# A change to a kernel

A Trainium2 kernel in raw Bass. Each change is traced through the code before it is run; then its result is given, and at the end why.

## The inputs

The reference program's inputs, by name, type and shape:

~~~text
x: float32 [2, 256, 128]
ctx_1024: float32 [2, 512, 128]
L0_xattn_sa_ln_g: float32 [128]
L0_xattn_sa_ln_b: float32 [128]
L0_xattn_sa_in_w: float32 [384, 128]
L0_xattn_sa_in_b: float32 [384]
L0_xattn_sa_out_w: float32 [128, 128]
L0_xattn_sa_out_b: float32 [128]
L0_xattn_ca_q_ln_g: float32 [128]
L0_xattn_ca_q_ln_b: float32 [128]
L0_xattn_ca_kv_ln_g: float32 [128]
L0_xattn_ca_kv_ln_b: float32 [128]
L0_xattn_ca_in_w: float32 [384, 128]
L0_xattn_ca_in_b: float32 [384]
L0_xattn_ca_out_w: float32 [128, 128]
L0_xattn_ca_out_b: float32 [128]
L0_xattn_moe_ln_g: float32 [128]
L0_xattn_moe_ln_b: float32 [128]
L0_xattn_router_w: float32 [8, 128]
L0_xattn_router_b: float32 [8]
L0_xattn_e_fc1_w: float32 [8, 512, 128]
L0_xattn_e_fc1_b: float32 [8, 512]
L0_xattn_e_fc2_w: float32 [8, 128, 512]
L0_xattn_e_fc2_b: float32 [8, 128]
~~~

## The kernel

This version passes the check below.

~~~python
from contextlib import ExitStack
import numpy as np
import concourse.bass as bass
from concourse import mybir
F32 = mybir.dt.float32
F32R = mybir.dt.float32r
BF16 = mybir.dt.bfloat16
ALU = mybir.AluOpType
ACT = mybir.ActivationFunctionType
AXX = mybir.AxisListType.X
D, H, E, DFF, B = 128, 16, 8, 512, 2
DH = D // H
L, S = 256, 512
EPS = 1e-5
SCALE = DH ** -0.5
NC1 = DFF // D
QT = L // 128
NP_TILES = 16
SLOTS = 9
ONES_PAIR = float(np.array([0x3F803F80], np.uint32).view(np.float32)[0])
MAXROW = SLOTS * DH
(SA_G, SA_B, CQ_G, CQ_B, CKV_G, CKV_B, MOE_G, MOE_B, SA_BQ, SA_BK, CA_BQ, CA_BK, FC1_B) = range(13)
NCOLS = FC1_B + E * NC1
SQ, SK, SV, SO, CQ, CK, CV, CO = range(8)
SA_BV, SA_BO, CA_BV, CA_BO = range(4)
PASS1 = (0, 8, 16, 24, 40, 48, 56, 64)
PASS2 = (15, 23, 31, 39, 52, 60, 68, 76)
CTX = ((2, 5, 6, 8, 10), (26, 28, 30, 32, 34))
OUT = (10, 11, 12, 14, 15, 16)
OUT_LATE = (10, 11, 12, 13, 13, 14, 15, 15, 16, 17)
S1_BANKS, S2_BANKS = 2, 3
N_STEPS = PASS2[7] + 10
def nbk(u):
    return 1 if u < 4 else 2
BASE = [0, 8, 16, 24, 32, 48, 64, 80, 96]
AFTER = {t: [] for t in range(-1, N_STEPS + 17)}
AFTER[-1] = [("xT", 0), ("qk", 0), ("xT", 1), ("qk", 1), ("v", 0), ("v", 1)]
for _u in range(8):
    AFTER[PASS1[_u] + 8].append(("m", _u))
for _b in range(B):
    for _t, _x in zip(CTX[_b], ("cs", "cn", "cT", "ck", "cv")):
        AFTER[_t].append((_x, _b))
for _u in range(8):
    for _t, _x in (zip(OUT, ("oT", "aT", "op", "yn", "yT", "cq")) if _u < 4 else
                   zip(OUT_LATE, ("oT", "aT", "op", "wn", "wT", "rt", "ex", "rg", "gT", "b2"))):
        AFTER[PASS2[_u] + _t].append((_x, _u))
for _n in range(E * B):
    AFTER[N_STEPS + _n].append(("e", _n))
MISC = {x: n for n, x in enumerate(
    x for t in AFTER for x in AFTER[t] if x[0] not in ("cs", "cn", "yn", "wn", "ex", "rg", "e"))}
SPLITS = [x for x in MISC if x[0] in ("qk", "ck", "cq")]
PARTS = [sum(2 if x[0] == "qk" else 1 for x in SPLITS[:j]) for j in range(len(SPLITS) + 1)]
NORMS = [("x", 0), ("x", 1)] + [
    {"cs": ("c", x[1]), "op": ("y" if x[1] < 4 else "w", x[1] % 4)}[x[0]]
    for t in AFTER for x in AFTER[t] if x[0] in ("cs", "op")]
NORM_TILES = {"x": QT, "c": S // 128, "y": 1, "w": 1}
def pass1_at(t):
    return next(((u, t - PASS1[u]) for u in range(8) if 0 <= t - PASS1[u] < 8), None)
def pass2_at(t):
    return next(((u, t - PASS2[u]) for u in range(8) if 0 <= t - PASS2[u] < 8), None)
def av_at(t):
    return next(((u, g) for u in range(8) for g in range(4) if t == PASS2[u] + 2 * g + 3), None)
def xattn_moe(nc, x, ctx_in, attn_w, cols, rows, rb, w1, w2, rw, b2, ident, tri, out):
    with ExitStack() as stack:
        def sb(name, shape, dt=F32):
            return stack.enter_context(nc.sbuf_tensor(name, shape, dt))
        def ps(name, shape, dt=F32):
            return stack.enter_context(nc.psum_tensor(name, shape, dt))
        def sem(name):
            return stack.enter_context(nc.semaphore(name))
        x_sb = sb("x_sb", [128, B * QT, D])
        c_sb = sb("c_sb", [128, B * 4, D])
        aw = sb("aw", [128, 8, D])
        col = sb("col", [128, NCOLS])
        row = sb("row", [128, 4, D])
        rb_bc = sb("rb_bc", [128, E])
        w1_sb = sb("w1_sb", [128, 2, NC1, D])
        w1_hi = sb("w1_hi", [128, E, NC1, D], F32R)
        w1_lo = sb("w1_lo", [128, E, NC1, D], F32R)
        w2_sb = sb("w2_sb", [128, E, NC1, D])
        rw_sb = sb("rw_sb", [128, E])
        b2_sb = sb("b2_sb", [E, D])
        idf = sb("idf", [128, 128])
        idb = sb("idb", [128, 128], BF16)
        tri_sb = sb("tri_sb", [128, E, E])
        stats = sb("stats", [128, 4, 6])
        mv = sb("mv", [128, len(NORMS), 4, 2])
        veps = sb("veps", [128, len(NORMS), 4])
        rstd = sb("rstd", [128, len(NORMS), 4])
        mhalf = sb("mhalf", [128, 4])
        z_lat = sb("z_lat", [128, B * QT, D])
        zx = zy = z_lat
        zc = c_sb
        xT = sb("xT", [128, B, L])
        cT = sb("cT", [128, B, S])
        yT = wT = xT
        wT_hi = sb("wT_hi", [128, B, L], F32R)
        wT_lo = sb("wT_lo", [128, B, L], F32R)
        v_self = sb("v_self", [128, B, 2, H, DH + 1])
        v_cross = sb("v_cross", [128, B, 4, H, DH + 1])
        part_q = sb("part_q", [128, 2 * B, 3, 128], BF16)
        part_k = sb("part_k", [128, B, 3, S], BF16)
        part_ks, part_kc = part_k[:, :, :, 0:L], part_k
        rest = sb("rest", [128, 512])
        q_op = sb("q_op", [128, 4, H, 128], BF16)
        k_self = sb("k_self", [128, B, H, L], BF16)
        k_cross = sb("k_cross", [128, B, H, S], BF16)
        negmax = sb("negmax", [128, 2, H])
        negmax_parts = sb("negmax_parts", [128, 2, 2, H], BF16)
        negmaxT = sb("negmaxT", [2 * H, 2, 128], BF16)
        probs = sb("probs", [128, NP_TILES, 512])
        av_sb = sb("av_sb", [128, 4, 128])
        rsum = sb("rsum", [128, H])
        attn = sb("attn", [128, D])
        attnT = sb("attnT", [128, 128])
        res = sb("res", [128, B * QT, D])
        x1 = sb("x1", [128, B * QT, D])
        res2 = res
        x2 = x1
        lg = sb("lg", [128, E])
        top = sb("top", [128, 1])
        above = sb("above", [128, E, E])
        ties = sb("ties", [128, E, E])
        rank = sb("rank", [128, E])
        shifted = sb("shifted", [128, E])
        ex = sb("ex", [128, E])
        den = sb("den", [128, 1])
        gates = sb("gates", [128, 2 * B, E])
        gatesT = sb("gatesT", [E, 2 * B, 128])
        warm = sb("warm", [128, 1])
        acc = x1
        s1 = ps("s1", [128, S1_BANKS, 512])
        s2 = ps("s2", [128, S2_BANKS, 512])
        avp = ps("avp", [128, 512])
        misc = ps("misc", [128, 2, 512])
        score_banks = [s1[:, k, :] for k in range(S1_BANKS)] + [s2[:, k, :] for k in range(S2_BANKS)]
        fc1_ring, fc2_ring = score_banks[0:4], [avp[:, :], score_banks[4]]
        scr_q = nc.dram_tensor("scr_q", [8, 3, D, 128], BF16, kind="Internal").ap()
        scr_ks = nc.dram_tensor("scr_ks", [B, 3, D, L], BF16, kind="Internal").ap()
        scr_kc = nc.dram_tensor("scr_kc", [B, 3, D, S], BF16, kind="Internal").ap()
        ld_x = [sem(f"ld_x{b}") for b in range(B)]
        ld_c = [sem(f"ld_c{b}") for b in range(B)]
        ld_aw, ld_aw2, ld_col, ld_row, ld_rb = sem("ld_aw"), sem("ld_aw2"), sem("ld_col"), sem("ld_row"), sem("ld_rb")
        ld_w1 = [sem(f"ld_w1_{e}") for e in range(E)]
        ld_w2, ld_rw, ld_b2 = sem("ld_w2"), sem("ld_rw"), sem("ld_b2")
        w1_hi_ready, w1_ready, wT_ready = sem("w1_hi_ready"), sem("w1_ready"), sem("wT_ready")
        ld_id, ld_tri = sem("ld_id"), sem("ld_tri")
        idb_ready, mhalf_ready, v_ones, av_zero = sem("idb_ready"), sem("mhalf_ready"), sem("v_ones"), sem("av_zero")
        q_wiped = [sem(f"q_wiped{u}") for u in range(4)]
        k_wiped = [sem(f"k_wiped{k}") for k in range(4)]
        var_ready, rstd_ready = sem("var_ready"), sem("rstd_ready")
        z_ready = {n: sem(f"z{n[0]}{n[1]}") for n in NORMS}
        misc_full = [sem(f"misc_full{k}") for k in range(2)]
        misc_read = [sem(f"misc_read{k}") for k in range(2)]
        hi_ready, parts_ready = sem("hi_ready"), sem("parts_ready")
        q_stored = [sem(f"q_stored{k}") for k in range(len(SPLITS))]
        k_stored = [sem(f"k_stored{k}") for k in range(len(SPLITS))]
        q_ready = [sem(f"q_ready{u}") for u in range(8)]
        k_ready = [sem(f"k_ready{k}") for k in range(4)]
        s1_full, s1_read = sem("s1_full"), sem("s1_read")
        negmax_ready = sem("negmax_ready")
        max_rows = [sem(f"max_rows{u}") for u in range(8)]
        s2_full, probs_ready = sem("s2_full"), sem("probs_ready")
        av_full, av_read = sem("av_full"), sem("av_read")
        res_ready, res2_ready = sem("res_ready"), sem("res2_ready")
        shifted_ready, ex_ready, gates_ready = sem("shifted_ready"), sem("ex_ready"), sem("gates_ready")
        fc1_full, gelu_ready, fc2_full, acc_step = sem("fc1_full"), sem("gelu_ready"), sem("fc2_full"), sem("acc_step")
        stored = sem("stored")
        dve_own = sem("dve_own")
        def bank(item):
            return MISC[item] % 2
        def wait_full(eng, item):
            eng.wait_ge(misc_full[bank(item)], MISC[item] // 2 + 1)
        def wait_free(eng, item):
            if MISC[item] // 2 > 0:
                eng.wait_ge(misc_read[bank(item)], MISC[item] // 2)
        def wait_read(eng, item):
            eng.wait_ge(misc_read[bank(item)], MISC[item] // 2 + 1)
        def parts_of(item):
            kind, idx = item
            tiles = lambda m: m[:, 0:L].rearrange("p (t c) -> p t c", c=128)
            if kind == "qk":
                return [(lambda m: m[:, L:2 * L], lambda t: part_ks[:, idx, t, :], SA_BK),
                        (tiles, lambda t: part_q[:, QT * idx:QT * (idx + 1), t, :], SA_BQ)]
            if kind == "ck":
                return [(lambda m: m[:, 0:S], lambda t: part_kc[:, idx, t, :], CA_BK)]
            return [(lambda m: m[:, 0:128], lambda t: part_q[:, idx, t, :], CA_BQ)]
        block = stack.enter_context(nc.Block())
        @block.sync
        def _(sp):
            tok = x.rearrange("(t p) d -> p t d", p=128)
            ctok = ctx_in.rearrange("(t p) d -> p t d", p=128)
            for b in range(B):
                sp.dma_start(x_sb[:, QT * b:QT * (b + 1), :], tok[:, QT * b:QT * (b + 1), :]).then_inc(ld_x[b], 16)
                if b == 0:
                    sp.dma_start(idf[:, :], ident).then_inc(ld_id, 16)
                    sp.dma_start(col[:, :], cols).then_inc(ld_col, 16)
                    sp.dma_start(aw[:, 0:4, :], attn_w[:, 0:4, :]).then_inc(ld_aw, 16)
            sp.dma_start(c_sb[:, 0:4, :], ctok[:, 0:4, :]).then_inc(ld_c[0], 16)
            sp.dma_start(row[:, :, :], rows.unsqueeze(0).broadcast_to([128, 4, D])).then_inc(ld_row, 16)
            sp.dma_start(aw[:, 4:8, :], attn_w[:, 4:8, :]).then_inc(ld_aw2, 16)
            experts_asked = 0
            for j, item in enumerate(SPLITS):
                kind, idx = item
                units = [QT * idx, QT * idx + 1] if kind == "qk" else [4 + idx] if kind == "cq" else []
                keys = {"qk": (scr_ks, part_ks, k_self, 0), "ck": (scr_kc, part_kc, k_cross, 2)}.get(kind)
                if keys:
                    scr, part, op, base = keys
                    sp.wait_ge(parts_ready, PARTS[j] + 1)
                    sp.dma_start(scr[idx].rearrange("t p c -> p t c"), part[:, idx]).then_inc(k_stored[j], 16)
                if units:
                    first = units[0]
                    sp.wait_ge(parts_ready, PARTS[j + 1])
                    sp.dma_start(scr_q[first:first + len(units)].rearrange("u t p c -> p u t c"),
                                 part_q[:, first % 4:first % 4 + len(units)]).then_inc(q_stored[j], 16)
                if keys:
                    sp.wait_ge(k_stored[j], 16)
                    sp.wait_ge(k_wiped[base + idx], 1)
                    for t in range(3):
                        src = scr[idx, t].rearrange("(d h) c -> d (h c)", d=DH)
                        sp.dma_start(op[3 * DH * t:3 * DH * (t + 1), idx],
                                     src.unsqueeze(0).broadcast_to([3, DH, src.shape[-1]])
                                     ).then_inc(k_ready[base + idx], 16)
                for u in units:
                    sp.wait_ge(q_stored[j], 16)
                    sp.wait_ge(q_wiped[u % 4], 1)
                    src = scr_q[u].rearrange("t (d h) c -> (t d) (h c)", d=DH)
                    sp.dma_start(q_op[0:MAXROW, u % 4], src.unsqueeze(0).broadcast_to([3, 3 * DH, H * 128])
                                 ).then_inc(q_ready[u], 16)
                if kind == "ck" and idx == 0:
                    sp.dma_start(c_sb[:, 4:8, :], ctok[:, 4:8, :]).then_inc(ld_c[1], 16)
                    sp.dma_start(rb_bc[:, :], rb.unsqueeze(0).broadcast_to([128, E])).then_inc(ld_rb, 16)
                    sp.dma_start(tri_sb[:, :, :], tri).then_inc(ld_tri, 16)
                    sp.dma_start(rw_sb[:, :], rw).then_inc(ld_rw, 16)
                    sp.dma_start(b2_sb[:, :], b2).then_inc(ld_b2, 16)
                if kind == "cq":
                    for e in range(2 * idx, 2 * idx + 2):
                        if e >= 2:
                            sp.wait_ge(w1_ready, e - 1)
                        sp.dma_start(w1_sb[:, e % 2], w1[:, e]).then_inc(ld_w1[e], 16)
                        sp.dma_start(w2_sb[:, e], w2[:, e]).then_inc(ld_w2, 16)
            out_t = out.rearrange("(t p) d -> p t d", p=128)
            for b in range(B):
                sp.wait_ge(acc_step, E * (b + 1))
                sp.dma_start(out_t[:, QT * b:QT * (b + 1), :], acc[:, QT * b:QT * (b + 1), :]).then_inc(stored, 16)
            sp.wait_ge(stored, 16 * B)
        @block.gpsimd
        def _(pool):
            def power(n):
                w = NORM_TILES[NORMS[n][0]]
                pool.wait_ge(var_ready, n + 1)
                nc.gpsimd.tensor_tensor(rstd[:, n, 0:w], veps[:, n, 0:w], mhalf[:, 0:w], ALU.pow).then_inc(rstd_ready, 1)
            def cut_w1(e):
                pool.wait_ge(ld_w1[e], 16)
                nc.gpsimd.tensor_scalar(w1_hi[:, e], w1_sb[:, e % 2], 1.0, 1.0, ALU.mult, ALU.mult).then_inc(w1_hi_ready, 1)
                pool.wait_ge(w1_hi_ready, e + 1)
                nc.gpsimd.tensor_tensor(w1_lo[:, e], w1_sb[:, e % 2], w1_hi[:, e].bitcast(F32), ALU.subtract).then_inc(w1_ready, 1)
            def wipe_q(u):
                nc.gpsimd.memset(q_op[:, u].bitcast(F32), 0.0).then_inc(q_wiped[u], 1)
            def wipe_k(blk):
                k = k_self[:, blk] if blk < 2 else k_cross[:, blk - 2]
                nc.gpsimd.memset(k.bitcast(F32), ONES_PAIR).then_inc(k_wiped[blk], 1)
            nc.gpsimd.memset(mhalf[:, :], -0.5).then_inc(mhalf_ready, 1)
            wipe_k(0)
            pool.wait_ge(mhalf_ready, 1)
            power(0)
            power(1)
            wipe_q(1)
            nc.gpsimd.memset(v_self[:], 1.0).then_inc(v_ones, 1)
            wipe_k(1)
            wipe_q(2)
            wipe_q(3)
            nc.gpsimd.memset(v_cross[:], 1.0).then_inc(v_ones, 1)
            wipe_k(2)
            pool.wait_ge(ld_row, 16)
            for b in range(B):
                pool.wait_ge(ld_x[b], 16)
            for t in range(B * QT):
                last = nc.gpsimd.tensor_tensor(res[:, t, :], x_sb[:, t, :], row[:, SA_BO, :], ALU.add)
            last.then_inc(res_ready, 1)
            power(2)
            wipe_k(3)
            for n in range(3, len(NORMS)):
                name, idx = NORMS[n]
                power(n)
                if name == "y":
                    wait_read(pool, ("op", idx))
                    nc.gpsimd.tensor_tensor(res2[:, idx, :], x1[:, idx, :], row[:, CA_BO, :], ALU.add).then_inc(res2_ready, 1)
                    if idx:
                        cut_w1(2 * idx - 2)
                        cut_w1(2 * idx - 1)
                    if idx == 3:
                        cut_w1(6)
                        cut_w1(7)
        @block.scalar
        def _(act):
            def identity(dst, src, bias, scale=1.0):
                return nc.scalar.activation(dst, src, ACT.Identity, bias=bias, scale=scale)
            def c(j):
                return col[:, j:j + 1]
            def extra(item):
                kind, idx = item[0], item[1]
                if kind == "ex":
                    act.wait_ge(shifted_ready, idx - 3)
                    nc.scalar.activation(ex[:, :], shifted[:, :], ACT.Exp).then_inc(ex_ready, 1)
                elif kind == "e":
                    gelus(idx)
                if kind in ("cs", "cn", "yn", "wn", "rt", "ex", "rg", "v", "cv", "op", "oT", "b2", "e"):
                    return
                wait_full(act, item)
                m = misc[:, bank(item), :]
                free = misc_read[bank(item)]
                if kind == "xT":
                    identity(xT[:, idx, :], m[:, 0:L], c(SA_B), c(SA_G)).then_inc(free, 1)
                elif kind == "cT":
                    identity(cT[:, idx, :], m[:, 0:S], c(CKV_B), c(CKV_G)).then_inc(free, 1)
                elif kind == "yT":
                    identity(yT[:, idx // 2, 128 * (idx % 2):128 * (idx % 2 + 1)], m[:, 0:128], c(CQ_B), c(CQ_G)).then_inc(free, 1)
                elif kind == "wT":
                    b, at = idx // 2 - 2, 128 * (idx % 2)
                    identity(wT_hi[:, b, at:at + 128], m[:, 0:128], c(MOE_B), c(MOE_G))
                    identity(wT[:, b, at:at + 128], m[:, 0:128], c(MOE_B), c(MOE_G)).then_inc(free, 1)
                elif kind in ("qk", "ck", "cq"):
                    if kind == "ck":
                        act.wait_ge(k_stored[SPLITS.index(("qk", idx))], 16)
                    elif kind == "cq":
                        act.wait_ge(q_stored[SPLITS.index(("qk", idx // 2))], 16)
                    for view, part, bias in parts_of(item):
                        last = identity(part(0), view(m), c(bias))
                    last.then_inc(hi_ready, 1)
                elif kind == "aT":
                    nc.scalar.copy(attnT[:, :], m[:, 0:128]).then_inc(free, 1)
                elif kind == "gT":
                    nc.scalar.copy(gatesT[:, idx - 4, :], m[0:E, 0:128]).then_inc(free, 1)
                elif kind == "m":
                    u = idx
                    if u >= 2:
                        act.wait_ge(max_rows[u - 2], 16)
                    nc.scalar.copy(negmaxT[:, u % 2, :], m.bitcast(BF16)[0:2 * H, 0:128]).then_inc(free, 1)
                    wait_read(act, item)
                    act.dma_start(q_op[MAXROW:MAXROW + 2, u % 4, :, :], negmaxT[:, u % 2, :]).then_inc(max_rows[u], 16)
            def gelus(n):
                e = n % E
                for cp in range(2):
                    act.wait_ge(fc1_full, 2 * n + cp + 1)
                    if n >= 3 and cp == 0:
                        act.wait_ge(fc2_full, n - 2)
                    for q in range(2):
                        k = 2 * cp + q
                        last = nc.scalar.activation(
                            probs[:, 2 * (n % 3) + cp, L * q:L * (q + 1)], fc1_ring[(2 * n + cp) % 4][:, L * q:L * (q + 1)],
                            ACT.Gelu, bias=c(FC1_B + e * NC1 + k))
                    last.then_inc(gelu_ready, 1)
            act.wait_ge(mhalf_ready, 1)
            nc.scalar.activation(warm[:, :], mhalf[:, 0:1], ACT.Exp)
            act.wait_ge(ld_col, 16)
            for item in AFTER[-1]:
                extra(item)
            for t in range(N_STEPS + B * E):
                if pass2_at(t):
                    u, s = pass2_at(t)
                    for k in range(nbk(u)):
                        n = BASE[u] + s * nbk(u) + k
                        act.wait_ge(s2_full, n + 1)
                        if n >= NP_TILES:
                            old = n - NP_TILES
                            ou = max(q for q in range(8) if BASE[q] <= old)
                            act.wait_ge(av_full, 4 * ou + (old - BASE[ou]) // (2 * nbk(ou)) + 1)
                        nc.scalar.activation(probs[:, n % NP_TILES, :], s2[:, n % S2_BANKS, :], ACT.Exp,
                                             scale=SCALE).then_inc(probs_ready, 1)
                if av_at(t) and av_at(t)[1] == 3:
                    u = av_at(t)[0]
                    act.wait_ge(av_full, 4 * (u + 1))
                    if u:
                        wait_full(act, ("oT", u - 1))
                    nc.scalar.copy(av_sb[:, :, :], avp[:, :].rearrange("p (g c) -> p g c", c=128)).then_inc(av_read, 1)
                for item in AFTER[t]:
                    extra(item)
        @block.vector
        def _(dve):
            own = [0]
            def link(ins):
                own[0] += 1
                ins.then_inc(dve_own, 1)
                dve.wait_ge(dve_own, own[0])
            def norm_stats(name, src):
                n, w = NORMS.index(name), NORM_TILES[name[0]]
                for t in range(w):
                    last = nc.vector.bn_stats(stats[:, t, :], src[:, t, :])
                link(last)
                for t in range(w):
                    last = nc.vector.bn_aggr(mv[:, n, t, :], stats[:, t, :])
                link(last)
                nc.vector.tensor_scalar_add(veps[:, n, 0:w], mv[:, n, 0:w, 1], EPS).then_inc(var_ready, 1)
            def norm(name, src, z):
                n, w = NORMS.index(name), NORM_TILES[name[0]]
                dve.wait_ge(rstd_ready, n + 1)
                for t in range(w):
                    last = nc.vector.tensor_scalar(z[:, t, :], src[:, t, :], mv[:, n, t, 0:1], rstd[:, n, t:t + 1],
                                                   ALU.subtract, ALU.mult)
                last.then_inc(z_ready[name], 1)
            def negmax_split(u):
                dve.wait_ge(s1_read, BASE[u + 1])
                if u >= 2:
                    wait_full(dve, ("m", u - 2))
                link(nc.vector.tensor_copy(negmax_parts[:, u % 2, 0, :], negmax[:, u % 2]))
                nc.vector.tensor_tensor(negmax_parts[:, u % 2, 1, :], negmax[:, u % 2],
                                        negmax_parts[:, u % 2, 0, :], ALU.subtract).then_inc(negmax_ready, 1)
            def split(item):
                j = SPLITS.index(item)
                m = misc[:, bank(item), :]
                wait_full(dve, item)
                dve.wait_ge(hi_ready, j + 1)
                for view, part, bias in parts_of(item):
                    last = nc.vector.scalar_tensor_tensor(view(rest), view(m), col[:, bias:bias + 1], part(0),
                                                          ALU.add, ALU.subtract)
                last.then_inc(misc_read[bank(item)], 1)
                wait_read(dve, item)
                for view, part, bias in parts_of(item):
                    link(nc.vector.tensor_copy(part(1), view(rest)))
                    last = nc.vector.tensor_tensor(part(2), view(rest), part(1), ALU.subtract)
                    last.then_inc(parts_ready, 1)
                dve.wait_ge(parts_ready, PARTS[j + 1])
            def values(item, v, bias):
                w = 2 if item[0] == "v" else 4
                wait_full(dve, item)
                for t in range(w):
                    last = nc.vector.tensor_tensor(
                        v[:, t, :, 0:DH], misc[:, bank(item), D * t:D * (t + 1)].rearrange("p (h d) -> p h d", d=DH),
                        row[:, bias, :].rearrange("p (h d) -> p h d", d=DH), ALU.add)
                last.then_inc(misc_read[bank(item)], 1)
            def rank_logits(item):
                wait_full(dve, item)
                nc.vector.tensor_tensor(lg[:, :], misc[:, bank(item), 0:E], rb_bc[:, :], ALU.add).then_inc(misc_read[bank(item)], 1)
                wait_read(dve, item)
                link(nc.vector.tensor_reduce(top[:, :], lg[:, :], AXX, ALU.max))
                nc.vector.tensor_scalar(shifted[:, :], lg[:, :], top[:, 0:1], None, ALU.subtract).then_inc(shifted_ready, 1)
                mine = lg[:, :].unsqueeze(2).broadcast_to([128, E, E])
                others = lg[:, :].unsqueeze(1).broadcast_to([128, E, E])
                link(nc.vector.tensor_tensor(ties[:, :, :], others, mine, ALU.is_equal))
                nc.vector.tensor_tensor(above[:, :, :], others, mine, ALU.is_gt)
                link(nc.vector.tensor_tensor(ties[:, :, :], ties[:, :, :], tri_sb[:, :, :], ALU.mult))
                link(nc.vector.tensor_tensor(above[:, :, :], above[:, :, :], ties[:, :, :], ALU.add))
                link(nc.vector.tensor_reduce(rank[:, :], above[:, :, :], AXX, ALU.add))
            def set_gates(u):
                dve.wait_ge(ex_ready, u - 3)
                link(nc.vector.scalar_tensor_tensor(rank[:, :], rank[:, :], 1.5, ex[:, :], ALU.is_lt, ALU.mult))
                link(nc.vector.tensor_reduce(den[:, :], rank[:, :], AXX, ALU.add))
                link(nc.vector.reciprocal(den[:, :], den[:, :]))
                nc.vector.tensor_scalar(gates[:, u - 4, :], rank[:, :], den[:, 0:1], None, ALU.mult).then_inc(gates_ready, 1)
                dve.wait_ge(gates_ready, u - 3)
            def add_expert(n):
                b, e = divmod(n, E)
                dve.wait_ge(fc2_full, n + 1)
                for q in range(QT):
                    t = QT * b + q
                    last = nc.vector.scalar_tensor_tensor(acc[:, t, :], fc2_ring[n % 2][:, D * q:D * (q + 1)],
                                                          gates[:, t, e:e + 1], acc[:, t, :], ALU.mult, ALU.add)
                last.then_inc(acc_step, 1)
                dve.wait_ge(acc_step, n + 1)
            def extra(item):
                kind, idx = item[0], item[1]
                if kind == "cs":
                    dve.wait_ge(ld_c[idx], 16)
                    norm_stats(("c", idx), c_sb[:, 4 * idx:4 * idx + 4, :])
                elif kind == "cn":
                    norm(("c", idx), c_sb[:, 4 * idx:4 * idx + 4, :], zc[:, 4 * idx:4 * idx + 4, :])
                elif kind in ("qk", "ck", "cq"):
                    split(item)
                elif kind == "v":
                    dve.wait_ge(ld_row, 16)
                    dve.wait_ge(v_ones, 1)
                    values(item, v_self[:, idx], SA_BV)
                elif kind == "cv":
                    dve.wait_ge(v_ones, 2)
                    values(item, v_cross[:, idx], CA_BV)
                elif kind == "oT":
                    wait_full(dve, item)
                    o = misc[:, bank(item), :].rearrange("p (h c) -> p h c", c=32)
                    link(nc.vector.reciprocal(rsum[:, :], o[:, :, DH]))
                    if idx:
                        wait_full(dve, ("aT", idx - 1))
                    nc.vector.tensor_tensor(attn[:, :].rearrange("p (h d) -> p h d", d=DH), o[:, :, 0:DH],
                                            rsum[:, :].unsqueeze(2).broadcast_to([128, H, DH]),
                                            ALU.mult).then_inc(misc_read[bank(item)], 1)
                    wait_read(dve, item)
                elif kind == "op":
                    wait_full(dve, item)
                    t = idx % 4
                    if idx < 4:
                        dve.wait_ge(res_ready, 1)
                    else:
                        dve.wait_ge(res2_ready, t + 1)
                    nc.vector.tensor_tensor(x1[:, t, :], misc[:, bank(item), 0:128], res[:, t, :],
                                            ALU.add).then_inc(misc_read[bank(item)], 1)
                    wait_read(dve, item)
                    norm_stats(("y" if idx < 4 else "w", t), x1[:, t:t + 1, :])
                elif kind == "yn":
                    norm(("y", idx), x1[:, idx:idx + 1, :], zy[:, idx:idx + 1, :])
                elif kind == "wn":
                    t = idx - 4
                    norm(("w", t), x2[:, t:t + 1, :], zx[:, t:t + 1, :])
                elif kind == "wT":
                    wait_read(dve, item)
                    b, at = idx // 2 - 2, 128 * (idx % 2)
                    nc.vector.tensor_tensor(wT_lo[:, b, at:at + 128], wT[:, b, at:at + 128],
                                            wT_hi[:, b, at:at + 128].bitcast(F32), ALU.subtract).then_inc(wT_ready, 1)
                elif kind == "rt":
                    if idx == 4:
                        dve.wait_ge(ld_rb, 16)
                        dve.wait_ge(ld_tri, 16)
                    rank_logits(item)
                elif kind == "rg":
                    set_gates(idx)
                elif kind == "b2":
                    wait_full(dve, item)
                    t = idx - 4
                    nc.vector.tensor_tensor(acc[:, t, :], misc[:, bank(item), 0:D], x2[:, t, :],
                                            ALU.add).then_inc(misc_read[bank(item)], 1)
                    wait_read(dve, item)
                elif kind == "e" and idx:
                    add_expert(idx - 1)
            nc.vector.memset(avp[:, :], 0.0).then_inc(av_zero, 1)
            nc.vector.memset(q_op[:, 0], 0.0).then_inc(q_wiped[0], 1)
            for b in range(B):
                dve.wait_ge(ld_x[b], 16)
                norm_stats(("x", b), x_sb[:, QT * b:QT * (b + 1), :])
                if b == 0:
                    dve.wait_ge(ld_id, 16)
                    nc.vector.tensor_copy(idb[:, :], idf[:, :]).then_inc(idb_ready, 1)
                    norm(("x", b), x_sb[:, QT * b:QT * (b + 1), :], zx[:, QT * b:QT * (b + 1), :])
            norm(("x", 1), x_sb[:, QT:2 * QT, :], zx[:, QT:2 * QT, :])
            dve.wait_ge(ld_col, 16)
            for item in AFTER[-1]:
                extra(item)
            for t in range(N_STEPS + B * E):
                for item in AFTER[t]:
                    if item[0] == "m":
                        negmax_split(item[1])
                if pass1_at(t):
                    u, s = pass1_at(t)
                    for k in range(nbk(u)):
                        n = BASE[u] + s * nbk(u) + k
                        dve.wait_ge(s1_full, n + 1)
                        if nbk(u) == 1:
                            dst = negmax[:, u % 2, 2 * s:2 * s + 2]
                            src = s1[:, n % S1_BANKS, :].rearrange("p (h k) -> p h k", h=2)
                        else:
                            dst = negmax[:, u % 2, 2 * s + k:2 * s + k + 1]
                            src = s1[:, n % S1_BANKS, :]
                        nc.vector.tensor_reduce(dst, src, AXX, ALU.max, negate=True).then_inc(s1_read, 1)
                for item in AFTER[t]:
                    extra(item)
            add_expert(B * E - 1)
        @block.tensor
        def _(pe):
            def mm(dst, lhsT, rhs, start=True, stop=True):
                return nc.tensor.matmul(dst, lhsT, rhs, start=start, stop=stop)
            def extra(item):
                kind, idx = item[0], item[1]
                if kind in ("cs", "cn", "yn", "wn", "ex", "rg"):
                    return
                if kind == "e":
                    fc1(idx)
                    if idx:
                        fc2(idx - 1)
                    return
                m = misc[:, bank(item), :]
                wait_free(pe, item)
                if kind in ("xT", "cT", "yT", "wT"):
                    name = (kind[0], idx % 4 if kind == "wT" else idx)
                    z = zc if kind == "cT" else z_lat
                    w = NORM_TILES[kind[0]]
                    pe.wait_ge(z_ready[name], 1)
                    for t in range(w):
                        last = nc.tensor.transpose(m[:, 128 * t:128 * (t + 1)], z[:, w * name[1] + t, :], idf[:, :])
                elif kind == "qk":
                    wait_read(pe, ("xT", idx))
                    mm(m[:, L:2 * L], aw[:, SK, :], xT[:, idx, :])
                    last = mm(m[:, 0:L], aw[:, SQ, :], xT[:, idx, :])
                elif kind == "v":
                    for t in range(2):
                        last = mm(m[:, D * t:D * (t + 1)], xT[:, idx, 128 * t:128 * (t + 1)], aw[:, SV, :])
                elif kind == "ck":
                    pe.wait_ge(ld_aw2, 16)
                    wait_read(pe, ("cT", idx))
                    last = mm(m, aw[:, CK, :], cT[:, idx, :])
                elif kind == "cv":
                    for t in range(4):
                        last = mm(m[:, D * t:D * (t + 1)], cT[:, idx, 128 * t:128 * (t + 1)], aw[:, CV, :])
                elif kind == "cq":
                    wait_read(pe, ("yT", idx))
                    last = mm(m[:, 0:128], aw[:, CQ, :], yT[:, idx // 2, 128 * (idx % 2):128 * (idx % 2 + 1)])
                elif kind == "m":
                    pe.wait_ge(negmax_ready, idx + 1)
                    pe.wait_ge(idb_ready, 1)
                    last = nc.tensor.transpose(m.bitcast(BF16)[0:2 * H, 0:128],
                                               negmax_parts[:, idx % 2].rearrange("p a h -> p (a h)"), idb[:, :])
                elif kind == "oT":
                    pe.wait_ge(av_read, idx + 1)
                    for g in range(4):
                        last = nc.tensor.transpose(m[:, 128 * g:128 * (g + 1)], av_sb[:, g, :], idf[:, :])
                elif kind == "aT":
                    wait_read(pe, ("oT", idx))
                    last = nc.tensor.transpose(m[:, 0:128], attn[:, :], idf[:, :])
                elif kind == "op":
                    wait_read(pe, ("aT", idx))
                    last = mm(m[:, 0:D], attnT[:, :], aw[:, SO if idx < 4 else CO, :])
                elif kind == "rt":
                    pe.wait_ge(ld_rw, 16)
                    wait_read(pe, ("wT", idx))
                    last = mm(m[:, 0:E], wT[:, idx // 2 - 2, 128 * (idx % 2):128 * (idx % 2 + 1)], rw_sb[:, :])
                elif kind == "gT":
                    pe.wait_ge(gates_ready, idx - 3)
                    last = nc.tensor.transpose(m[0:E, 0:128], gates[:, idx - 4, :], idf[:, :])
                elif kind == "b2":
                    pe.wait_ge(ld_b2, 16)
                    wait_read(pe, ("gT", idx))
                    last = mm(m[:, 0:D], gatesT[:, idx - 4, :], b2_sb[:, :])
                last.then_inc(misc_full[bank(item)], 1)
            def keys(u):
                return k_self[:, u // 2] if u < 4 else k_cross[:, u // 2 - 2]
            def pass1(u, s, p):
                k, h = keys(u), 2 * s + p
                if h == 0:
                    pe.wait_ge(q_ready[u], 16)
                    pe.wait_ge(k_ready[u // 2], 16 * 3)
                n = BASE[u] + h * nbk(u) // 2
                if n >= S1_BANKS and (p == 0 or nbk(u) == 2):
                    pe.wait_ge(s1_read, n - S1_BANKS + 1)
                if nbk(u) == 1:
                    last = mm(s1[:, n % S1_BANKS, L * p:L * (p + 1)], q_op[:, u % 4, h, :], k[:, h, :])
                else:
                    last = mm(s1[:, n % S1_BANKS, :], q_op[:, u % 4, h, :], k[:, h, :])
                if p == 1 or nbk(u) == 2:
                    last.then_inc(s1_full, 1)
            def pass2(u, s, p):
                k, h, chunks = keys(u), 2 * s + p, 2 * nbk(u)
                if h == 0:
                    pe.wait_ge(max_rows[u], 16)
                n = BASE[u] + h * nbk(u) // 2
                if n >= S2_BANKS and (p == 0 or nbk(u) == 2):
                    pe.wait_ge(probs_ready, n - S2_BANKS + 1)
                for kc in range(chunks):
                    at = 128 * ((h * chunks + kc) % 4)
                    last = mm(s2[:, n % S2_BANKS, at:at + 128], k[:, h, 128 * kc:128 * (kc + 1)], q_op[:, u % 4, h, :])
                if p == 1 or nbk(u) == 2:
                    last.then_inc(s2_full, 1)
            def times_v(u, g):
                b, chunks = (u // 2) % 2, 2 * nbk(u)
                v = v_self[:, b] if u < 4 else v_cross[:, b]
                if g == 0:
                    wait_read(pe, ("v" if u < 4 else "cv", b))
                    if u:
                        pe.wait_ge(av_read, u)
                pe.wait_ge(probs_ready, BASE[u] + 2 * (g + 1) * nbk(u))
                for kc in range(chunks):
                    for j in range(4):
                        h = 4 * g + j
                        n = BASE[u] + (h * chunks + kc) // 4
                        at = 128 * ((h * chunks + kc) % 4)
                        last = mm(avp[32 * j:32 * j + DH + 1, 128 * g:128 * (g + 1)], v[:, kc, h, :],
                                  probs[:, n % NP_TILES, at:at + 128], start=kc == 0, stop=kc == chunks - 1)
                last.then_inc(av_full, 1)
            def fc1(n):
                b, e = divmod(n, E)
                if n == 0:
                    pe.wait_ge(s1_read, BASE[8])
                    pe.wait_ge(probs_ready, BASE[8])
                    pe.wait_ge(av_read, 8)
                    pe.wait_ge(w1_ready, E)
                    pe.wait_ge(ld_w2, 16 * E)
                if e == 0:
                    pe.wait_ge(wT_ready, QT * (b + 1))
                for cp in range(2):
                    f = 2 * n + cp
                    if f >= 4:
                        pe.wait_ge(gelu_ready, f - 3)
                    for q in range(2):
                        k, dst = 2 * cp + q, fc1_ring[f % 4][:, L * q:L * (q + 1)]
                        mm(dst, w1_hi[:, e, k, :], wT_hi[:, b, :], stop=False)
                        mm(dst, w1_hi[:, e, k, :], wT_lo[:, b, :], start=False, stop=False)
                        last = mm(dst, w1_lo[:, e, k, :], wT_hi[:, b, :], start=False)
                    last.then_inc(fc1_full, 1)
            def fc2(n):
                b, e = divmod(n, E)
                pe.wait_ge(gelu_ready, 2 * n + 2)
                if n >= 2:
                    pe.wait_ge(acc_step, n - 1)
                for q in range(QT):
                    for k in range(NC1):
                        hidden = probs[:, 2 * (n % 3) + k // 2, L * (k % 2) + 128 * q:L * (k % 2) + 128 * (q + 1)]
                        last = mm(fc2_ring[n % 2][:, D * q:D * (q + 1)], hidden, w2_sb[:, e, k, :],
                                  start=k == 0, stop=k == NC1 - 1)
                last.then_inc(fc2_full, 1)
            pe.wait_ge(ld_id, 16)
            pe.wait_ge(ld_aw, 16)
            pe.wait_ge(av_zero, 1)
            for item in AFTER[-1]:
                extra(item)
            for t in range(N_STEPS + B * E):
                for p in range(2):
                    if pass1_at(t):
                        pass1(*pass1_at(t), p)
                    if pass2_at(t):
                        pass2(*pass2_at(t), p)
                if av_at(t):
                    times_v(*av_at(t))
                for item in AFTER[t]:
                    extra(item)
            fc2(B * E - 1)
def kernel(**inputs):
    import concourse.bacc as bacc
    from concourse.bass_utils import run_bass_kernel_spmd
    a = {k.replace("L0_xattn_", ""): np.asarray(v) for k, v in inputs.items()}
    order = np.arange(D).reshape(H, DH).T.reshape(D)
    def qkvo(in_w, out_w):
        wq, wk, wv = in_w[0:D], in_w[D:2 * D], in_w[2 * D:]
        return [wq[order].T, wk[order].T, wv.T, out_w.T]
    attn_w = np.stack(qkvo(a["sa_in_w"], a["sa_out_w"]) + qkvo(a["ca_in_w"], a["ca_out_w"]), axis=1)
    sab, cab = a["sa_in_b"], a["ca_in_b"]
    cols = np.stack([a["sa_ln_g"], a["sa_ln_b"], a["ca_q_ln_g"], a["ca_q_ln_b"], a["ca_kv_ln_g"], a["ca_kv_ln_b"],
                     a["moe_ln_g"], a["moe_ln_b"], sab[0:D][order], sab[D:2 * D][order],
                     cab[0:D][order], cab[D:2 * D][order], *a["e_fc1_b"].reshape(E * NC1, D)], axis=1)
    rows = np.stack([sab[2 * D:], a["sa_out_b"], cab[2 * D:], a["ca_out_b"]])
    e = np.arange(E)
    host = {
        "x": a["x"].reshape(B * L, D),
        "ctx_in": a["ctx_1024"].reshape(B * S, D),
        "attn_w": attn_w,
        "cols": cols,
        "rows": rows,
        "rb": a["router_b"],
        "w1": a["e_fc1_w"].transpose(2, 0, 1).reshape(D, E, NC1, D),
        "w2": a["e_fc2_w"].reshape(E, D, NC1, D).transpose(3, 0, 2, 1),
        "rw": a["router_w"].T,
        "b2": a["e_fc2_b"],
        "ident": np.eye(128, dtype=np.float32),
        "tri": np.broadcast_to((e[None, :] < e[:, None]).astype(np.float32), (128, E, E)),
    }
    nc = bacc.Bacc("TRN2", target_bir_lowering=False, num_devices=1)
    arrays, args = {}, []
    for name, v in host.items():
        v = np.ascontiguousarray(v)
        arrays[name + "_dram"] = v
        args.append(nc.dram_tensor(name + "_dram", v.shape, mybir.dt.from_np(v.dtype), kind="ExternalInput").ap())
    out = nc.dram_tensor("out_dram", [B * L, D], F32, kind="ExternalOutput").ap()
    xattn_moe(nc, *args, out)
    r = run_bass_kernel_spmd(nc, [arrays], core_ids=[0])
    return r.results[0]["out_dram"].reshape(B, L, D)
~~~

## The check

Each version is built for the chip and then run in the instruction-level simulator with its race detector on. The run must end, and the outputs must be finite and agree with the reference within bounds. A version can fail by a data race, a semaphore race, a deadlock, NaN or inf, wrong values, a read of memory that it has not written, or a refusal by the build. The simulator fills memory that was never written with NaN and refuses most reads of bytes that still belong to an earlier tile.

## Change 1, to the kernel above

~~~diff
--- before.py
+++ after.py
@@ -23,29 +23,35 @@
 NCOLS = FC1_B + E * NC1
 SQ, SK, SV, SO, CQ, CK, CV, CO = range(8)
 SA_BV, SA_BO, CA_BV, CA_BO = range(4)
-PASS1 = (0, 8, 16, 24, 40, 48, 56, 64)
-PASS2 = (15, 23, 31, 39, 52, 60, 68, 76)
-CTX = ((2, 5, 6, 8, 10), (26, 28, 30, 32, 34))
-OUT = (10, 11, 12, 14, 15, 16)
-OUT_LATE = (10, 11, 12, 13, 13, 14, 15, 15, 16, 17)
+PASS1 = (0, 16, 32, 48, 80, 96, 112, 128)
+PASS2 = (26, 44, 60, 76, 104, 120, 136, 152)
+M_LAG = 2
+V_LAG = 3
+CTX = ((2, 10, 12, 16, 20), (52, 56, 60, 64, 68))
+OUT = (21, 23, 25, 28, 29, 31)
+OUT_LATE = (21, 23, 25, 27, 27, 29, 31, 31, 33, 35)
+OUT_LAST = (19, 20, 21, 22, 22, 23, 24, 24, 25, 26)
+DVE_LAG = {"qk": 0, "ck": 1, "cv": 1, "cq": 1, "oT": 1, "op": 1, "rt": 1, "wT": 1}
 S1_BANKS, S2_BANKS = 2, 3
-N_STEPS = PASS2[7] + 10
+N_STEPS = PASS2[7] + 19
 def nbk(u):
     return 1 if u < 4 else 2
 BASE = [0, 8, 16, 24, 32, 48, 64, 80, 96]
 AFTER = {t: [] for t in range(-1, N_STEPS + 17)}
 AFTER[-1] = [("xT", 0), ("qk", 0), ("xT", 1), ("qk", 1), ("v", 0), ("v", 1)]
 for _u in range(8):
-    AFTER[PASS1[_u] + 8].append(("m", _u))
+    AFTER[PASS1[_u] + 15 + M_LAG].append(("m", _u))
 for _b in range(B):
     for _t, _x in zip(CTX[_b], ("cs", "cn", "cT", "ck", "cv")):
         AFTER[_t].append((_x, _b))
 for _u in range(8):
     for _t, _x in (zip(OUT, ("oT", "aT", "op", "yn", "yT", "cq")) if _u < 4 else
-                   zip(OUT_LATE, ("oT", "aT", "op", "wn", "wT", "rt", "ex", "rg", "gT", "b2"))):
+                   zip(OUT_LATE if _u < 7 else OUT_LAST, ("oT", "aT", "op", "wn", "wT", "rt", "ex", "rg", "gT", "b2"))):
         AFTER[PASS2[_u] + _t].append((_x, _u))
 for _n in range(E * B):
     AFTER[N_STEPS + _n].append(("e", _n))
+AFTER_DVE = {t: [x for s in AFTER for x in AFTER[s] if s + (DVE_LAG.get(x[0], 0) if 0 <= s < N_STEPS - 4 else 0) == t]
+             for t in AFTER}
 MISC = {x: n for n, x in enumerate(
     x for t in AFTER for x in AFTER[t] if x[0] not in ("cs", "cn", "yn", "wn", "ex", "rg", "e"))}
 SPLITS = [x for x in MISC if x[0] in ("qk", "ck", "cq")]
@@ -55,11 +61,11 @@
     for t in AFTER for x in AFTER[t] if x[0] in ("cs", "op")]
 NORM_TILES = {"x": QT, "c": S // 128, "y": 1, "w": 1}
 def pass1_at(t):
-    return next(((u, t - PASS1[u]) for u in range(8) if 0 <= t - PASS1[u] < 8), None)
+    return next(((u, t - PASS1[u]) for u in range(8) if 0 <= t - PASS1[u] < H), None)
 def pass2_at(t):
-    return next(((u, t - PASS2[u]) for u in range(8) if 0 <= t - PASS2[u] < 8), None)
+    return next(((u, t - PASS2[u]) for u in range(8) if 0 <= t - PASS2[u] < H), None)
 def av_at(t):
-    return next(((u, g) for u in range(8) for g in range(4) if t == PASS2[u] + 2 * g + 3), None)
+    return next(((u, g) for u in range(8) for g in range(4) if t == PASS2[u] + 4 * g + 3 + V_LAG), None)
 def xattn_moe(nc, x, ctx_in, attn_w, cols, rows, rb, w1, w2, rw, b2, ident, tri, out):
     with ExitStack() as stack:
         def sb(name, shape, dt=F32):
@@ -358,9 +364,9 @@
                 extra(item)
             for t in range(N_STEPS + B * E):
                 if pass2_at(t):
-                    u, s = pass2_at(t)
-                    for k in range(nbk(u)):
-                        n = BASE[u] + s * nbk(u) + k
+                    u, h = pass2_at(t)
+                    if nbk(u) == 2 or h % 2:
+                        n = BASE[u] + h * nbk(u) // 2
                         act.wait_ge(s2_full, n + 1)
                         if n >= NP_TILES:
                             old = n - NP_TILES
@@ -534,22 +540,21 @@
             for item in AFTER[-1]:
                 extra(item)
             for t in range(N_STEPS + B * E):
-                for item in AFTER[t]:
-                    if item[0] == "m":
-                        negmax_split(item[1])
                 if pass1_at(t):
-                    u, s = pass1_at(t)
-                    for k in range(nbk(u)):
-                        n = BASE[u] + s * nbk(u) + k
+                    u, h = pass1_at(t)
+                    n = BASE[u] + h * nbk(u) // 2
+                    if nbk(u) == 2:
                         dve.wait_ge(s1_full, n + 1)
-                        if nbk(u) == 1:
-                            dst = negmax[:, u % 2, 2 * s:2 * s + 2]
-                            src = s1[:, n % S1_BANKS, :].rearrange("p (h k) -> p h k", h=2)
-                        else:
-                            dst = negmax[:, u % 2, 2 * s + k:2 * s + k + 1]
-                            src = s1[:, n % S1_BANKS, :]
-                        nc.vector.tensor_reduce(dst, src, AXX, ALU.max, negate=True).then_inc(s1_read, 1)
-                for item in AFTER[t]:
+                        nc.vector.tensor_reduce(negmax[:, u % 2, h:h + 1], s1[:, n % S1_BANKS, :], AXX, ALU.max,
+                                                negate=True).then_inc(s1_read, 1)
+                    elif h % 2:
+                        dve.wait_ge(s1_full, n + 1)
+                        nc.vector.tensor_reduce(negmax[:, u % 2, h - 1:h + 1],
+                                                s1[:, n % S1_BANKS, :].rearrange("p (h k) -> p h k", h=2), AXX, ALU.max,
+                                                negate=True).then_inc(s1_read, 1)
+                    if h == H - 1:
+                        negmax_split(u)
+                for item in AFTER_DVE[t]:
                     extra(item)
             add_expert(B * E - 1)
         @block.tensor
@@ -620,31 +625,28 @@
                 last.then_inc(misc_full[bank(item)], 1)
             def keys(u):
                 return k_self[:, u // 2] if u < 4 else k_cross[:, u // 2 - 2]
-            def pass1(u, s, p):
-                k, h = keys(u), 2 * s + p
+            def pass1(u, h):
+                k = keys(u)
                 if h == 0:
                     pe.wait_ge(q_ready[u], 16)
                     pe.wait_ge(k_ready[u // 2], 16 * 3)
-                n = BASE[u] + h * nbk(u) // 2
-                if n >= S1_BANKS and (p == 0 or nbk(u) == 2):
+                n, at = BASE[u] + h * nbk(u) // 2, (L * (h % 2) if nbk(u) == 1 else 0)
+                if n >= S1_BANKS and at == 0:
                     pe.wait_ge(s1_read, n - S1_BANKS + 1)
-                if nbk(u) == 1:
-                    last = mm(s1[:, n % S1_BANKS, L * p:L * (p + 1)], q_op[:, u % 4, h, :], k[:, h, :])
-                else:
-                    last = mm(s1[:, n % S1_BANKS, :], q_op[:, u % 4, h, :], k[:, h, :])
-                if p == 1 or nbk(u) == 2:
+                last = mm(s1[:, n % S1_BANKS, at:at + k.shape[-1]], q_op[:, u % 4, h, :], k[:, h, :])
+                if h % 2 or nbk(u) == 2:
                     last.then_inc(s1_full, 1)
-            def pass2(u, s, p):
-                k, h, chunks = keys(u), 2 * s + p, 2 * nbk(u)
+            def pass2(u, h):
+                k, chunks = keys(u), 2 * nbk(u)
                 if h == 0:
                     pe.wait_ge(max_rows[u], 16)
                 n = BASE[u] + h * nbk(u) // 2
-                if n >= S2_BANKS and (p == 0 or nbk(u) == 2):
+                if n >= S2_BANKS and (h % 2 == 0 or nbk(u) == 2):
                     pe.wait_ge(probs_ready, n - S2_BANKS + 1)
                 for kc in range(chunks):
                     at = 128 * ((h * chunks + kc) % 4)
                     last = mm(s2[:, n % S2_BANKS, at:at + 128], k[:, h, 128 * kc:128 * (kc + 1)], q_op[:, u % 4, h, :])
-                if p == 1 or nbk(u) == 2:
+                if h % 2 or nbk(u) == 2:
                     last.then_inc(s2_full, 1)
             def times_v(u, g):
                 b, chunks = (u // 2) % 2, 2 * nbk(u)
@@ -699,11 +701,10 @@
             for item in AFTER[-1]:
                 extra(item)
             for t in range(N_STEPS + B * E):
-                for p in range(2):
-                    if pass1_at(t):
-                        pass1(*pass1_at(t), p)
-                    if pass2_at(t):
-                        pass2(*pass2_at(t), p)
+                if pass1_at(t):
+                    pass1(*pass1_at(t))
+                if pass2_at(t):
+                    pass2(*pass2_at(t))
                 if av_at(t):
                     times_v(*av_at(t))
                 for item in AFTER[t]:
~~~

### Trace

1. The hunks in order.
 - Constants: PASS1, PASS2, CTX and OUT* move to a grid of one head per step. New are M_LAG, V_LAG, DVE_LAG, OUT_LAST and N_STEPS = 152+19 = 171.
 - AFTER: `m` moves to PASS1+17, unit 7 uses OUT_LAST, and AFTER_DVE is a copy with seven kinds delayed one step. MISC, SPLITS and NORMS are recomputed from AFTER.
 - `pass1_at`, `pass2_at`: 16 steps. `av_at`: PASS2+4g+6.
 - ACT: one exp per step, on s2, probs, probs_ready.
 - DVE: reduces on s1 and negmax, `negmax_split` at h == 15, items from AFTER_DVE.
 - PE: pass1 and pass2 take (u, h), and the p loop goes.

2. Pass 1 banks. `n, at = BASE[u] + h * nbk(u) // 2, ...`: for u=0, h=0,1 give n=0 with at=0,256; h=14,15 give n=7; for u=4, h=0 gives 32 and h=15 gives 47. `s1_full` rises at odd h, or at every h when nbk is 2. DVE reduces on the same heads with `wait_ge(s1_full, n + 1)`. The free wait `s1_read, n - 1` is made when at == 0, so no half is written while DVE still reads that bank. For nbk 2, at is always 0. `k.shape[-1]` is 256 or 512, filling half a bank or a whole one. Pass1 windows 0-15, 16-31, 32-47, 48-63, 80-95 and on to 128-143 do not overlap.

3. Pass 2. Windows 26-41, 44-59, 60-75, 76-91, then 104 to 167. PE waits `probs_ready, n - 2` at even h (nbk 1) or every h; ACT exps the tile at the same step, after `s2_full, n + 1`. PE at tile n needs exp n-3, which is earlier. Is a probs slot overwritten early? For u=5, h=12 (n=60, old=44, group 3 of unit 4), `av_full` 20 comes from PE step 122, and exp is at 132. For u=4, n=32 the old tile is 16, of unit 2, read at step 66. There is no cycle.

4. `times_v` at PASS2+4g+6 waits for BASE+2(g+1)nbk, the tiles of heads up to 4g+3, three steps older. Group 3 falls at 44, 62, 78, 94, 122, 138, 154, 170; the next unit's group 0 at 50, 66, 82, 110, 126, 142, 158. So `av_read, u` is always raised first. ACT's copy waits on `("oT", u - 1)`: for u=1 the copy is at 62 and oT0 at 47; for u=7, 170 against 157.

5. negmax. The split at h == 15 opens with `wait_ge(s1_read, BASE[u + 1])`, so DVE's own reduces have completed. This respects the Trainium skill's warning that the Vector pipeline flush does not make a same-engine read-after-write safe. negmax_parts[u%2] is rewritten after `wait_full(dve, ("m", u - 2))`: unit 2 at step 47 against m0 at 17, unit 7 at 143 against m5 at 113. PE's `m` waits `negmax_ready` two steps after the split. `max_rows` is issued at 17, 33, 49, 65, 97, 113, 129, 145; pass 2 needs it at 26, 44, 60, 76, 104, 120, 136, 152.

6. MISC order: 0-5 prologue; cT0 6 (12), ck0 7 (16), m0 8 (17), cv0 9 (20), m1 10, oT0 11 (47), m2 12 and aT0 13 (49), op0 14 (51), yT0 15, cq0 16 (57), cT1 17 (60), ck1 18 (64), m3 19 and oT1 20 (65), aT1 21, cv1 22 (68), op1 23 (69), and so on. Does the one-step delay close a cycle? PE's item k waits for the read of k-2. A delayed DVE item of step s runs at s+1, behind a reduce whose matmul PE issues at s+1 before that step's items. Among the misc items a cycle therefore needs items k and k-2, or a producer and its PE consumer, in one step. At most two misc items share a step (49, 65, 97, 129, 145, 171). Tightest: oT1 at 65 needs ck1 (step 64), which DVE splits at 65, where no pass 1 runs. cv0 at 20 needs ck0, split at 17. aT waits on oT two steps later. These close.

7. Does the delay reorder DVE against its counters? AFTER_DVE scans s upwards, so a delayed item precedes the next step's own. op0 (51) and cs1 (52) both land on 52, op0 first, and NORMS lists ("y",0) before ("c",1). So `var_ready` counts the right norms, n=3 then n=4. Kinds feeding `hi_ready` and `parts_ready` share the same delay outside the prologue, so SPLITS order holds: qk0, qk1, ck0, cq0, ck1, cq1, cq2, cq3. b2 is not delayed; at 139 and 155 no delayed item of an adjacent earlier step is outstanding.

8. Pool follows NORMS: y0 (power, res2), c1, y1 with cuts 0 and 1, y2 with cuts 2 and 3, y3 with cuts 4 to 7. Does it lock with SP? ld_w1[0] follows cq0 (57) with no wait; ld_w1[2] follows cq1 (75) and needs cut 0, after op1 (69). ld_w1[4] follows cq2 (91) and needs cut 2. ld_w1[6] follows cq3 (107) and needs cut 4, ahead of cuts 6 and 7. power(w0) is wanted only after op4 at 129. The chain moves forward only.

9. Operands of pass 1 at 80, 96, 112, 128 need cq0..cq3 at 57, 75, 91, 107, and ck0, ck1 at 16, 64. SP reaches each beforehand. The refill of q_op[0] follows cq0, which descends from oT0, hence from the end of unit 0's pass 2.

10. Late units. op4 129 (DVE 130), wn 131, wT 131: PE waits `z_ready` after that step's pass1, so DVE's reduce at 131 is not starved. rt4 is at 134 on DVE; ex and rg at 135; gT at 137. rg6 at 167 follows rt6 at 166. `shifted` and `ex` are rewritten after `set_gates` of the previous unit.

11. Unit 7 beside the experts, where the delay is 0 from step 167. AFTER[171] = b2_6, oT7, e0; aT7 172, op7 173, wn and wT 174, rt 175, ex and rg 176, gT 177, b2 178. fc1(0) at 171 waits for av_read 8 (ACT 170), s1_read and probs_ready. At 174 PE waits on DVE's wn, which stands behind add_expert(1) at 173; fc2(1) is issued at 173. At 176 DVE waits for `ex`, and ACT's gelus(4) needs fc2_full 2, also from 173. fc1(8) at 179 needs wT_ready 4, raised from 174. add_expert(8) at 180 follows b2_7. The last add_expert(15) is outside the loop as before.

12. Shared buffers. z_lat, the xT/yT/wT buffer, x1 and attnT are rewritten only after chains that pass through their last reader: yT2 over xT[:, 1] follows unit 2's times_v, which waits on v1; attnT by aT1 (67) follows op0 (51) through DVE's reads. gelu's probs slots 0-5 are written after ACT has waited `av_full` 32.

13. Weighing. No fault was met. The riskiest change is the delayed DVE list against PE's two misc banks; PE issuing `pass1(*pass1_at(t))` ahead of `for item in AFTER[t]` closes it, with no two dependent delayed items in one step. The second risk, norm order at step 52, is closed by the ascending scan in AFTER_DVE. The forecast is a pass.

Verdict before the run: it passes the check (chance of passing: 90 in 100).

### Result

The version passed the check.

## Why change 1 passed

A near version read memory that it had not written, or went out of bounds:

~~~text
RuntimeError: Attempt to read data for sbuf tensor gates (id: 57) accessed memory that's uninitialized
~~~

From that version to this one:

~~~diff
--- before.py
+++ after.py
@@ -31,4 +31,5 @@
 OUT = (21, 23, 25, 28, 29, 31)
 OUT_LATE = (21, 23, 25, 27, 27, 29, 31, 31, 33, 35)
+OUT_LAST = (19, 20, 21, 22, 22, 23, 24, 24, 25, 26)
 DVE_LAG = {"qk": 0, "ck": 1, "cv": 1, "cq": 1, "oT": 1, "op": 1, "rt": 1, "wT": 1}
 S1_BANKS, S2_BANKS = 2, 3
@@ -46,5 +47,5 @@
 for _u in range(8):
     for _t, _x in (zip(OUT, ("oT", "aT", "op", "yn", "yT", "cq")) if _u < 4 else
-                   zip(OUT_LATE, ("oT", "aT", "op", "wn", "wT", "rt", "ex", "rg", "gT", "b2"))):
+                   zip(OUT_LATE if _u < 7 else OUT_LAST, ("oT", "aT", "op", "wn", "wT", "rt", "ex", "rg", "gT", "b2"))):
         AFTER[PASS2[_u] + _t].append((_x, _u))
 for _n in range(E * B):
~~~

The easiest break is the meeting of unit 7's late chain with the second batch's experts. `add_expert(8)` reads `gates[:, t, e:e + 1]` for t = 2 and 3 on DVE at step 171 + 9 = 180. Slot 3 is written only by `set_gates(7)`, item `rg` of unit 7. `add_expert` has no wait on `gates_ready`: before its read it waits only on `fc2_full`; DVE program order puts `set_gates`, with its closing wait, first.

`OUT_LAST` keeps it right: `rg` falls at 152 + 24 = 176 and `b2` at 178, both ahead of 180; `set_gates` then waits `gates_ready` before DVE goes on.

The near version gave unit 7 `OUT_LATE`, so `rg` fell at 152 + 31 = 183. Nothing held DVE at 180: `wT` of unit 7 sat at 179, so `fc1(8)` could get `wT_ready` 4. `add_expert(8)` then reached slot 3 three steps before its write. The message names `gates` but not the instruction; the printed code has only one other reader, `gT`, and it waits for `gates_ready`, so the read is that of `add_expert`. The rule comes from the check: a version can fail by a read of memory that it has not written.

On a chip. No chip run of this version is shown, and a pass in the simulator leaves that open.

The trace in hindsight. The forecast was right. Step 11 decided it: it places "ex and rg 176" and "add_expert(8) at 180 follows b2_7", which puts the write of `gates` slot 3 before its first read. It does not name `gates` or say that `add_expert` has no wait on `gates_ready`, and step 13 ranked the delayed DVE list as riskiest instead.

Step 6 is false for unit 7: "aT waits on oT two steps later" is one step there, 171 to 172. That is harmless, since items from step 167 on have no DVE delay.

Step 1's "one exp per step" holds for units 4 to 7 only: in units 0 to 3 the exp runs at odd heads, one in two steps, which changes no later step. The other counts recompute. No step rested on left-out lines. The pass settles the doubts about a cycle through the two misc banks.

To carry over. When a step table is stretched, compare the last producer's step with the fixed step at which a later phase on the same engine first reads its buffer. Do so above all where the reader has no wait of its own on the write's semaphore, as with `gates` before `add_expert`.
